# A change to a kernel

A Trainium2 kernel in raw Bass. Each change is traced through the code before it is run; then its result is given, and at the end why.

## The inputs

From the reference program:

~~~python
kernel_name = 'mk_seq_preln_d1_jaxref_r4_c3c013'
~~~

The reference program's inputs, by name, type and shape:

~~~text
L0_attn_x: float32 [4, 2048, 512]
L0_attn_time_maa_k: float32 [1, 1, 512]
L0_attn_time_maa_v: float32 [1, 1, 512]
L0_attn_time_maa_r: float32 [1, 1, 512]
L0_attn_time_maa_g: float32 [1, 1, 512]
L0_attn_time_decay: float32 [32, 1]
L0_attn_time_faaaa: float32 [32, 1]
L0_attn_Wr: float32 [512, 512]
L0_attn_Wk: float32 [512, 512]
L0_attn_Wv: float32 [512, 512]
L0_attn_Wg: float32 [512, 512]
L0_attn_Wo: float32 [512, 512]
L0_attn_gamma: float32 [512]
L0_attn_beta: float32 [512]
L0_ffn_W0: float32 [2048, 512]
L0_ffn_bias0: float32 [2048]
L0_ffn_W1: float32 [512, 2048]
L0_ffn_bias1: float32 [512]
~~~

## The kernel

This version passes the check below. Parts that the changes do not touch are left out, as marked.

~~~python
from contextlib import ExitStack
import numpy as np
import concourse.bass as bass
from concourse import mybir
F32, F16, I32 = mybir.dt.float32, mybir.dt.float16, mybir.dt.int32
ALU = mybir.AluOpType
ACT = mybir.ActivationFunctionType
AX = mybir.AxisListType
P = 128
C = 512
H, N = 32, 16
G = C // P
HID = 2048
Q = 64
BT, NT = 256, 2
NCH = BT // Q
T = 2048
NH = HID // P
UNITS = 16
RING = 5
LN_EPS = 1e-5
GN_EPS = 1e-5 * 144
KS = 2.0 ** 10
ATT_S = 2.0 ** -5
STATE_S = 2.0 ** -7
YG_S = 2.0 ** -1
EXP_BITS = 0x7F800000
RSQRT_MAGIC = 0x5F3759DF
def due(count):
    return not isinstance(count, int) or count > 0
RSQRT_STEPS = 11
# ... lines 32 to 45 left out
PASSES = ((0, 0), (0, 1), (1, 0))
STACK_PER = 16 * 3
K_, R_, V_, G_, O_ = range(5)
ORDER = (K_, R_, V_, G_, O_)
PIECES = 8
PREPARED_AT = (("R1", "V0", "V1", "X1", "G0", "sc1", "G1", "sc2"),
               ("V0", "V1", "X1", "G0", "sc1", "G1", "sc2", "sc3"))
SQRT_BIAS = 0x1FC00000
POW2_PER = 7
def piece(n, place):
    return PIECES * n + PREPARED_AT[n].index(place) if n < 2 and place in PREPARED_AT[n] else None
def rows(t):
    return slice(P * t, P * t + P)
def by_head(ap):
    return ap.rearrange("p (h d) -> p h d", h=H)
def program(nc, ctx, a, consts, x, out, wd, nb):
    def sb(name, shape, dt=F32, own=ctx):
        return own.enter_context(nc.sbuf_tensor(name, shape, dt))
    def ps(name, shape, dt=F32):
        return ctx.enter_context(nc.psum_tensor(name, shape, dt))
    def sem(name):
        return ctx.enter_context(nc.semaphore(name))
# ... lines 68 to 71 left out
    def x_rows(x, n):
        return x[NT * n:NT * n + NT, :, :].rearrange("t p c -> p t c")
    ident = sb("ident", [P, P])
    WT = sb("WT", [P, 5, 2, G, C], F16)
# ... lines 76 to 106 left out
    B = ps("B", [P, C])
# ... lines 108 to 123 left out
    s_vh, s_vl, s_vw, s_vwh, s_vwl, s_kN, s_tg, s_gT = (
        sem(f"s_{v}") for v in ("vh", "vl", "vw", "vwh", "vwl", "kN", "tg", "gT"))
    s_sc, s_am, s_ah, s_al, s_av, s_in, s_kv, s_km, s_S, s_wsf, s_Sh, s_Sl, s_yi, s_y = (
        sem(f"s_{v}") for v in ("sc", "am", "ah", "al", "av", "in", "kv", "km", "S", "wsf", "Sh", "Sl", "yi", "y"))
    s_sq, s_gs, s_gn, s_yn, s_yT, s_af, s_yg, s_ygh, s_ygl, s_Wo, s_x1, s_zero = (
# ... lines 129 to 131 left out
    LN_STEPS = 2 * NT + 2 + RSQRT_STEPS
    LN_PER, GN_PER = 2 + RSQRT_STEPS, 1 + RSQRT_STEPS
# ... lines 134 to 154 left out
    def dve_dx(eng, n):
        eng.wait_ge(s_xT, NT * (n + 1))
        eng.wait_ge(s_carry, n + 1)
        eng.tensor_tensor(dx[:, :, :], xnT[:, :, 0:BT], xnT[:, :, 1:BT + 1], ALU.subtract).then_inc(s_dx, 1)
    def dve_mix(eng, n, m, g):
        if g == 0:
            if m == 0:
                eng.wait_ge(s_dx, n + 1)
            before = 4 * n + m - 1
            if due(before):
                eng.wait_ge(s_ml, before)
        last = eng.scalar_tensor_tensor(out=mixf[:, m % 2, g, :], in0=dx[:, g, :], scalar=maa[:, m, g:g + 1],
                                        in1=xnT[:, g, 1:BT + 1], op0=ALU.mult, op1=ALU.add)
        if g == G - 1:
            last.then_inc(s_mix, 1)
    def act_norm(eng, n):
        eng.wait_ge(s_ln, LN_PER * (n + 1))
        for t in range(NT):
            eng.activation(xa[:, t, :], xa[:, t, :], ACT.Identity, bias=ln_n[:, t:t + 1],
                           scale=ln_r[:, t:t + 1]).then_inc(s_xn, 1)
    def act_xT(eng, n):
        if due(n):
            eng.wait_ge(s_dx, n)
            eng.wait_ge(s_mix, 4 * n)
        eng.wait_ge(s_carry, n + 1)
        for t in range(NT):
            eng.wait_ge(s_X, NT * n + t + 1)
            src = T32 if t else B[:, :]
            eng.activation(xnT[:, :, 1 + P * t:1 + P * t + P], src.rearrange("p (g t) -> p g t", g=G),
                           ACT.Copy).then_inc(s_xT, 1)
    def act_mix_hi(eng, n, m):
        eng.wait_ge(s_mix, 4 * n + m + 1)
        if m >= 2:
            eng.wait_ge((s_pK, s_pR)[m - 2], 2 * n + 2)
        elif due(2 * n):
            eng.wait_ge((s_pV, s_pG)[m], 2 * n)
        eng.activation(mix[:, m % 2, 0, :, :], mixf[:, m % 2, :, :], ACT.Copy).then_inc(s_mh, 1)
    def mix_lo(eng, n, m):
        eng.wait_ge(s_mh, 4 * n + m + 1)
        eng.tensor_tensor(mix[:, m % 2, 1, :, :], mixf[:, m % 2, :, :], mix[:, m % 2, 0, :, :],
                          ALU.subtract).then_inc(s_ml, 1)
    def pe_X(eng, n, t):
        eng.wait_ge(s_xn, NT * n + t + 1)
        dst = T32 if t else B
        for g in range(G):
            tr = eng.transpose(dst[:, rows(g)], xa[:, t, rows(g)], ident[:, :])
        tr.then_inc(s_X, 1)
    def place_of(j):
        if j < RING:
            return ring[:, j, :, :].rearrange("p k e -> p (k e)")
        if j < RING + 2:
            return hT[:, 8 * (j - RING):8 * (j - RING) + 8, :].rearrange("p k t -> p (k t)")
        return x1[:, 1, :, :].rearrange("p t c -> p (t c)").bitcast(F16)
    def raw_piece(j):
        return place_of(j).bitcast(F32)
    def parts_of(j):
        return place_of(j).rearrange("p (k e) -> p k e", k=2)
    def sp_raw(eng, n, j):
        if n == 0:
            source = W0[2 * P * j:2 * P * (j + 1), :]
        else:
            eng.wait_ge(s_stash[j], 16)
            source = W1[:, 2 * P * j:2 * P * (j + 1)]
        source = source.rearrange("(b p) c -> p b c", p=P)
        eng.dma_start(raw_piece(j).rearrange("p (b c) -> p b c", b=2 if n == 0 else G), source).then_inc(s_raw[j], 16)
# ... lines 220 to 237 left out
    def prepare():
# ... lines 239 to 245 left out
        dist, after, same = (tabs[:, Q * k:Q * k + Q] for k in range(3))
# ... lines 247 to 255 left out
        tp = own.enter_context(nc.psum_tensor("tp", [P, 3, 2, C], F32))
        landed = [own.enter_context(nc.semaphore(f"landed{u}")) for u in range(5)]
        s_tab, s_sum, s_all, s_tr, s_hi, s_lo = (
            own.enter_context(nc.semaphore(f"s_{v}")) for v in ("tab", "sum", "all", "tr", "hi", "lo"))
        s_scl = [own.enter_context(nc.semaphore(f"s_scl{u}")) for u in range(5)]
        nq = NT * 8
        def full(u):
            return 16 * G if u in (K_, R_) else 16
        def load(eng, u):
            if u in (K_, R_):
                source = weights[u].rearrange("(b q e) c -> b e q c", b=G, q=4)
                for b in range(G):
                    eng.dma_start(raw[:, u, b, :], source[b]).then_inc(landed[u], 16)
            else:
                eng.dma_start(raw[:, u, :, :], weights[u].rearrange("(b p) c -> p b c", p=P)).then_inc(landed[u], 16)
        def act_square(eng, u):
            eng.wait_ge(landed[u], full(u))
            if due(ORDER.index(u)):
                eng.wait_ge(s_sum, ORDER.index(u))
            eng.activation(junk[:, :], raw[:, u, :, :].rearrange("p b c -> p (b c)"), ACT.Square,
                           accum_out=sums[:, u:u + 1]).then_inc(s_sum, 1)
        def pool_most(eng, u):
            eng.wait_ge(s_sum, ORDER.index(u) + 1)
            eng.partition_all_reduce(sums[:, u:u + 1], sums[:, u:u + 1], P,
                                     bass.bass_isa.ReduceOp.max).then_inc(s_all, 1)
        def dve_scale(eng, u):
            eng.wait_ge(s_all, ORDER.index(u) + 1)
            for k in range(POW2_PER - 1):
                dve_power(eng, k, s_scl[u], 0, sums[:, u:u + 1], rho[:, u:u + 1], scl[:, u:u + 1])
            eng.wait_ge(s_scl[u], POW2_PER - 1)
        def act_hi(eng, u):
            eng.wait_ge(s_scl[u], POW2_PER - 1)
            for half in range(2):
                at = 2 * ORDER.index(u) + half
                eng.wait_ge(s_tr, at + 1)
                eng.activation(WT[:, u, 0, 2 * half:2 * half + 2, :], tp[:, at % 3, :, :], ACT.Identity,
                               scale=scl[:, u:u + 1]).then_inc(s_hi, 1)
        def dve_lo(eng, u):
            for half in range(2):
                at = 2 * ORDER.index(u) + half
                two = slice(2 * half, 2 * half + 2)
                eng.wait_ge(s_hi, at + 1)
                eng.scalar_tensor_tensor(out=WT[:, u, 1, two, :], in0=tp[:, at % 3, :, :], scalar=scl[:, u:u + 1],
                                         in1=WT[:, u, 0, two, :], op0=ALU.mult, op1=ALU.subtract).then_inc(s_lo, 1)
        def act_exps(eng):
            eng.wait_ge(s_n, 8)
            for q in range(nq):
                eng.activation(wmask[:, q, :], dist, ACT.Exp, scale=ep[:, q:q + 1]).then_inc(s_x, 1)
            eng.activation(wb[:, :], wb[:, :], ACT.Exp).then_inc(s_x, 1)
            eng.activation(wk[:, :], wk[:, :], ACT.Exp).then_inc(s_x, 1)
            eng.activation(ws[:, :], ec[:, :], ACT.Exp, scale=-float(Q)).then_inc(s_x, 1)
# ... lines 307 to 392 left out
                                if u == V_:
                                    tr = eng.matmul(dst, src, centring[:, :], start=True, stop=True)
                                else:
                                    tr = eng.transpose(dst, src, ident[:, :])
                        tr.then_inc(s_tr, 1)
            @block.scalar
            def _(eng):
                eng.dma_start(en[:, :], decay.rearrange("h o -> (h o)").partition_broadcast(P)).then_inc(s_tab, 16)
                eng.dma_start(tabs[:, :], consts["tabs"]).then_inc(s_tab, 16)
                eng.dma_start(un[:, :], bonus.rearrange("h o -> (h o)").partition_broadcast(P)).then_inc(s_tab, 16)
                eng.wait_ge(s_tab, 48)
                eng.activation(en[:, :], en[:, :], ACT.Exp).then_inc(s_e0, 1)
                act_norm(eng, 0)
                act_xT(eng, 0)
                act_square(eng, K_)
                act_square(eng, R_)
                act_mix_hi(eng, 0, 0)
                act_hi(eng, K_)
                act_mix_hi(eng, 0, 1)
                act_square(eng, V_)
                act_hi(eng, R_)
                act_square(eng, G_)
                act_hi(eng, V_)
                act_square(eng, O_)
                act_hi(eng, G_)
                act_exps(eng)
                act_hi(eng, O_)
            @block.gpsimd
            def _(eng):
                pool_most(eng, K_)
                pool_most(eng, R_)
                mix_lo(eng, 0, 0)
                mix_lo(eng, 0, 1)
                for u in (V_, G_, O_):
                    pool_most(eng, u)
            @block.vector
            def _(eng):
                for k in range(LN_STEPS):
                    dve_ln(eng, 0, k)
                eng.memset(xnT[:, :, 0:1], 0.0).then_inc(s_carry, 1)
                dve_exponents(eng)
                eng.wait_ge(s_maa, 64)
                dve_dx(eng, 0)
                for m in range(2):
                    for g in range(G):
                        dve_mix(eng, 0, m, g)
                for u in ORDER:
                    dve_scale(eng, u)
                    dve_lo(eng, u)
                dve_tables(eng)
        own.close()
    prepare()
    kT = sb("kT", [P, 2, G, BT], F16)
    rT = sb("rT", [P, 2, G, BT], F16)
    kx = sb("kx", [P, 4, G, BT], F16)
    rx = sb("rx", [P, 4, G, BT], F16)
    vbd = sb("vbd", [P, NT, 2, 2, 2, C // 2], F16)
    kN = sb("kN", [P, 2, G, NT, P], F16)
    vN = sb("vN", [P, NT, 2, 2, C // 2], F16)
    vw32 = sb("vw32", [P, C])
    vw = sb("vw", [P, NT, 2, C], F16)
    gT = sb("gT", [P, G, BT])
    att32 = sb("att32", [P, 2, C])
    att = sb("att", [P, 2, 2, 2 * C], F16)
    kv = sb("kv", [P, C])
    S = sb("S", [P, C])
    Shl = sb("Shl", [P, 2, 2, C], F16)
    yi = sb("yi", [P, C])
    ysq = yi
    y = sb("y", [P, NT, C])
    gn_s, gn_a, gn_r, gn_t = (sb(f"gn_{c}", [P, NT, H]) for c in "sart")
    ygT = sb("ygT", [P, G, BT])
    yg = sb("yg", [P, 2, G, BT], F16)
    f_bn = sb("f_bn", [P, NT, 6])
    f_mv = sb("f_mv", [P, NT, 2])
    fl_a, fl_r, fl_t, fl_n = (sb(f"fl_{c}", [P, NT]) for c in "artn")
    xh = sb("xh", [P, NT, C], F16)
    xT = sb("xT", [P, NT, G, P], F16)
    e16 = sb("e16", [P, NT, C], F16)
    sc = ps("sc", [P, 2, C])
    Y = ps("Y", [P, 2, C])
    F = ps("F", [P, 2, C])
    def in_step(n):
        return n < nb, 1 <= n <= nb, 2 <= n <= nb + 1, n + 1 < nb, 3 <= n <= nb + 2
    def act_piece_square(eng, n, j):
        q = PIECES * n + j
        eng.wait_ge(s_raw[j], 16 * (n + 1))
        if due(q):
            eng.wait_ge(s_psq, q)
        eng.activation(xh[:, :, :].rearrange("p t c -> p (t c)"), raw_piece(j), ACT.Square,
                       accum_out=f_sum[:, q:q + 1]).then_inc(s_psq, 1)
    def pool_piece_most(eng, k):
        if k < 2:
            eng.wait_ge(s_psq, 4 * k + 4)
            most = f_sum[:, 4 * k:4 * k + 4]
        else:
            eng.wait_ge(s_pm, 1)
            most = f_most[:, :]
        eng.partition_all_reduce(most, most, P, bass.bass_isa.ReduceOp.max).then_inc(s_pall, 1)
    def dve_piece_most(eng):
        eng.wait_ge(s_psq, 2 * PIECES)
        eng.tensor_reduce(f_most[:, :], f_sum[:, PIECES:2 * PIECES], AX.X, ALU.max).then_inc(s_pm, 1)
    def dve_piece_scale(eng, k):
        eng.wait_ge(s_pall, k + 1)
        at = slice(4 * k, 4 * k + 4) if k < 2 else slice(PIECES, PIECES + 1)
        most = f_sum[:, at] if k < 2 else f_most[:, :]
        for i in range(POW2_PER):
            dve_power(eng, i, s_pscl, POW2_PER * k, most, f_rho[:, at], f_scl[:, at])
    def piece_scale(q):
        k = q // 4 if q < PIECES else 2
        at = q if q < PIECES else PIECES
        return f_scl[:, at:at + 1], POW2_PER * k + POW2_PER - 1
    def pe_prepare(eng, n, place):
        q = piece(n, place)
        if q is None:
            return
        j = q % PIECES
        eng.wait_ge(s_raw[j], 16 * (n + 1))
        if due(q):
            eng.wait_ge(s_plo, q)
        for i in range(2):
            for b in range(G):
                if n == 0:
                    src = raw_piece(j)[:, C * i + P * b:C * i + P * b + P]
                else:
                    src = raw_piece(j)[:, 2 * P * b + P * i:2 * P * b + P * i + P]
                tr = eng.transpose(F[:, i, rows(b)], src, ident[:, :])
        tr.then_inc(s_ptr, 1)
    def act_prepare(eng, n, place):
        q = piece(n, place)
        if q is None:
            return
        scale, made = piece_scale(q)
        eng.wait_ge(s_pscl, made)
        eng.wait_ge(s_ptr, q + 1)
        eng.wait_ge(s_psq, PIECES * n + q % PIECES + 1)
        eng.activation(parts_of(q % PIECES)[:, :, 0:C], F[:, :, :], ACT.Identity, scale=scale).then_inc(s_phi, 1)
    def dve_prepare(eng, n, place):
        q = piece(n, place)
        if q is None:
            return
        scale, made = piece_scale(q)
        eng.wait_ge(s_pscl, made)
        eng.wait_ge(s_phi, q + 1)
        parts = parts_of(q % PIECES)
        eng.scalar_tensor_tensor(out=parts[:, :, C:2 * C], in0=F[:, :, :], scalar=scale, in1=parts[:, :, 0:C],
                                 op0=ALU.mult, op1=ALU.subtract).then_inc(s_plo, 1)
    def sp_prepared(eng, q):
        eng.wait_ge(s_plo, q + 1)
        j = q % PIECES
        eng.dma_start(wd[q].rearrange("p (k e) -> p k e", k=2), parts_of(j)).then_inc(s_stash[j], 16)
    def pe_project_T(eng, out, w, n, m, half):
        for gg in range(2):
            g = 2 * half + gg
            for i, (a, b) in enumerate(PASSES):
                for kk in range(G):
                    mm = eng.matmul(out[:, gg * BT:(gg + 1) * BT], WT[:, w, a, kk, rows(g)],
                                    mix[:, m % 2, b, kk, :], start=(i == 0 and kk == 0), stop=(i == 2 and kk == G - 1))
        return mm
    def pe_mixed(eng, n, m):
        eng.wait_ge(s_ml, 4 * n + m + 1)
        eng.wait_ge(s_mh, 4 * n + m + 1)
    def pe_K(eng, n, half):
        if due(n):
            eng.wait_ge(s_am, 8 * (n - 1) + 7 + half)
        pe_project_T(eng, sc[:, half, :], K_, n, 0, half).then_inc(s_pK, 1)
    def pe_R(eng, n, half):
        if half == 0:
            if due(n - 1):
                eng.wait_ge(s_x1, NT * (n - 1))
            pe_project_T(eng, B, R_, n, 1, 0).then_inc(s_pR, 1)
        else:
            if due(NCH * n):
                eng.wait_ge(s_km, NCH * n)
            pe_project_T(eng, T32, R_, n, 1, 1).then_inc(s_pR, 1)
    def pe_V(eng, n, t):
        if due(NT * n):
            eng.wait_ge(s_yi if t else s_y, NT * n)
        for i, (a, b) in enumerate(PASSES):
            for kk in range(G):
                mm = eng.matmul(Y[:, t, :], mix[:, 0, a, kk, rows(t)], WT[:, V_, b, kk, :],
                                start=(i == 0 and kk == 0), stop=(i == 2 and kk == G - 1))
        mm.then_inc(s_pV, 1)
    def pe_yT(eng, n):
        p = n - 1
        if n < nb:
            eng.wait_ge(s_kl, 2 * n + 2)
        else:
            eng.wait_ge(s_am, 8 * nb)
        for t in range(NT):
            eng.wait_ge(s_yn, NT * p + t + 1)
            for g in range(G):
                tr = eng.transpose(sc[:, t, rows(g)], y[:, t, rows(g)], ident[:, :])
            tr.then_inc(s_yT, 1)
    def pe_scores(eng, n, c):
        if c == 0:
            eng.wait_ge(s_kx, STACK_PER * (n + 1))
            eng.wait_ge(s_rx, STACK_PER * (n + 1))
            if due(n):
                eng.wait_ge(s_af, G * n)
        for x in range(2):
            if c:
                eng.wait_ge(s_am, 8 * n + 2 * (c - 1) + x + 1)
            for gg in range(2):
                g = 2 * x + gg
                for q in range(4):
                    for p in range(2):
                        head = slice(Q * p, Q * p + Q)
                        mm = eng.matmul(sc[Q * p:Q * p + Q, x, gg * BT + Q * q:gg * BT + Q * q + Q],
                                        kx[head, q, g, Q * c:Q * c + Q], rx[head, q, g, Q * c:Q * c + Q],
                                        start=True, stop=True)
            mm.then_inc(s_sc, 1)
    def pe_att_v(eng, n, t):
        if t:
            eng.wait_ge(s_y, NT * n + 1)
        else:
            eng.wait_ge(s_vl, NT * n + 1)
        eng.wait_ge(s_vbd[t], 64 * (n + 1))
        eng.wait_ge(s_al, 8 * n + 4 * t + 4)
        for q in range(16):
            for i, (a, b) in enumerate(PASSES):
                for cc in range(2):
                    mm = eng.matmul(Y[Q * cc:Q * cc + Q, 0, 2 * N * q:2 * N * (q + 1)],
                                    att[:, cc, a, Q * q:Q * q + Q], vbd[:, t, cc, b, :, N * q:N * q + N],
                                    start=(i == 0), stop=(i == 2))
                    if q == 15 and i == 2:
                        mm.then_inc(s_av, 1)
    def pe_from_state(eng, n, t):
        eng.wait_ge(s_km, NCH * n + 2 * t + 2)
        if n == 0 and t == 0:
            eng.wait_ge(s_zero, 2)
        if due(NCH * n + 2 * t + 1):
            eng.wait_ge(s_Sl, NCH * n + 2 * t + 1)
        for g in range(G):
            for i, (a, b) in enumerate(PASSES):
                for cc in range(2):
                    at = P * t + Q * cc
                    mm = eng.matmul(Y[Q * cc:Q * cc + Q, 1, rows(g)], rT[:, a, g, at:at + Q],
                                    Shl[:, cc, b, rows(g)], start=(i == 0), stop=(i == 2))
                    if g == G - 1 and i == 2:
                        mm.then_inc(s_in, 1)
    def pe_kv(eng, n, t, ahead):
        if t == 0:
            if ahead:
                eng.wait_ge(s_xT, NT * (n + 2))
            else:
                eng.wait_ge(s_rl, 2 * n + 2)
            eng.wait_ge(s_vl, NT * n + 2)
        else:
            eng.wait_ge(s_km, NCH * n + 1)
            eng.wait_ge(s_yi, NT * n + 1)
        eng.wait_ge(s_vwl, NT * n + t + 1)
        eng.wait_ge(s_vwh, NT * n + t + 1)
        eng.wait_ge(s_kN, 16 * (n + 1))
        for g in range(G):
            for i, (a, b) in enumerate(PASSES):
                for cc in range(2):
                    part = slice(Q * cc, Q * cc + Q)
                    dst = Y[:, 1, rows(g)] if cc else T32[:, rows(g)]
                    mm = eng.matmul(dst, kN[part, a, g, t, :], vw[part, t, b, rows(g)],
                                    start=(i == 0), stop=(i == 2))
                    if g == G - 1 and i == 2:
                        mm.then_inc(s_kv, 1)
    def pe_G(eng, n, half, ahead):
        if half == 0:
            pe_mixed(eng, n, 3)
            eng.wait_ge(s_rl, 2 * n + 1)
            if ahead:
                eng.wait_ge(s_xT, NT * (n + 1) + 1)
        else:
            eng.wait_ge(s_gT, 2 * n + 1)
        pe_project_T(eng, B, G_, n, 3, half).then_inc(s_pG, 1)
    def pe_Wo(eng, n, t):
        p = n - 1
        if t == 0:
            if n < nb:
                eng.wait_ge(s_gT, 2 * n + 2)
            if due(p):
                eng.wait_ge(s_x1, NT * p)
        else:
            eng.wait_ge(s_x1, NT * p + 1)
        eng.wait_ge(s_ygl, NT * p + t + 1)
        for i, (a, b) in enumerate(PASSES):
            for kk in range(G):
                mm = eng.matmul(B[:, :], yg[:, a, kk, rows(t)], WT[:, O_, b, kk, :],
                                start=(i == 0 and kk == 0), stop=(i == 2 and kk == G - 1))
        mm.then_inc(s_Wo, 1)
    def pe_up(eng, n, j):
        f = n - 2
        use = UNITS * f + j
        eng.wait_ge(s_w[use % RING], 16 * (use // RING + 1))
        if j == 0:
            eng.wait_ge(s_fx, 16 * (f + 1))
        if j >= 2:
            eng.wait_ge(s_h, NH * f + 2 * (j - 2) + 2)
        elif due(f):
            eng.wait_ge(s_e, NT * (f - 1) + j + 1)
        else:
            eng.wait_ge(s_plo, 2 * PIECES)
        for i in range(2):
            for a in range(2):
                for kk in range(G):
                    mm = eng.matmul(F[:, j % 2, i * BT:(i + 1) * BT],
                                    ring[:, use % RING, i, a * C + kk * P:a * C + (kk + 1) * P], xT[:, :, kk, :],
                                    start=(kk == 0 and a == 0), stop=(kk == G - 1 and a == 1))
        mm.then_inc(s_up, 1)
    def pe_down(eng, f, j):
        use = UNITS * f + 8 + j
        eng.wait_ge(s_w[use % RING], 16 * (use // RING + 1))
        if j == 0:
            eng.wait_ge(s_h, NH * (f + 1))
        for i in range(2):
            k = 2 * j + i
            for t in range(NT):
                for a in range(2):
                    mm = eng.matmul(F[:, t, :], hT[:, k, rows(t)], ring[:, use % RING, i, a * C:(a + 1) * C],
                                    start=(k == 0 and a == 0), stop=(k == NH - 1 and a == 1))
        mm.then_inc(s_dn, 1)
    def pe_step(eng, n):
        att_n, tail, ff, ahead, late = in_step(n)
        if att_n:
            pe_mixed(eng, n, 0)
            pe_K(eng, n, 0)
        if late:
            pe_down(eng, n - 3, 4)
        if att_n:
            pe_K(eng, n, 1)
        if late:
            pe_down(eng, n - 3, 5)
        if att_n:
            pe_mixed(eng, n, 1)
            pe_R(eng, n, 0)
        if late:
            pe_down(eng, n - 3, 6)
        if att_n:
            pe_R(eng, n, 1)
            pe_prepare(eng, n, "R1")
        if late:
            pe_down(eng, n - 3, 7)
        if att_n:
            pe_mixed(eng, n, 2)
            pe_V(eng, n, 0)
            pe_prepare(eng, n, "V0")
        if ff:
            pe_up(eng, n, 0)
        if att_n:
            pe_V(eng, n, 1)
            pe_prepare(eng, n, "V1")
        if ff:
            pe_up(eng, n, 1)
        if tail:
            pe_yT(eng, n)
        if ff:
            pe_up(eng, n, 2)
        if ahead:
            eng.wait_ge(s_rl, 2 * n + 1)
            pe_X(eng, n + 1, 0)
            eng.wait_ge(s_rl, 2 * n + 2)
            pe_X(eng, n + 1, 1)
            pe_prepare(eng, n, "X1")
        if ff:
            pe_up(eng, n, 3)
        if att_n:
            pe_scores(eng, n, 0)
            pe_kv(eng, n, 0, ahead)
            pe_G(eng, n, 0, ahead)
            pe_prepare(eng, n, "G0")
        if ff:
            pe_up(eng, n, 4)
        if att_n:
            pe_scores(eng, n, 1)
            pe_prepare(eng, n, "sc1")
        if ff:
            pe_up(eng, n, 5)
        if att_n:
            pe_G(eng, n, 1, ahead)
            pe_prepare(eng, n, "G1")
        if ff:
            pe_up(eng, n, 6)
        if att_n:
            pe_att_v(eng, n, 0)
            pe_from_state(eng, n, 0)
            pe_scores(eng, n, 2)
            pe_prepare(eng, n, "sc2")
        if ff:
            pe_up(eng, n, 7)
        if tail:
            pe_Wo(eng, n, 0)
        if att_n:
            pe_kv(eng, n, 1, ahead)
        if ff:
            pe_down(eng, n - 2, 0)
        if att_n:
            pe_scores(eng, n, 3)
            pe_prepare(eng, n, "sc3")
        if ff:
            pe_down(eng, n - 2, 1)
        if tail:
            pe_Wo(eng, n, 1)
        if ff:
            pe_down(eng, n - 2, 2)
        if att_n:
            pe_att_v(eng, n, 1)
            pe_from_state(eng, n, 1)
        if ff:
            pe_down(eng, n - 2, 3)
    def dve_lo(eng, projected, dst, half):
        g2 = slice(2 * half, 2 * half + 2)
        return eng.scalar_tensor_tensor(out=dst[:, 1, g2, :], in0=projected.rearrange("p (g t) -> p g t", g=2),
                                        scalar=1.0 / KS, in1=dst[:, 0, g2, :], op0=ALU.mult, op1=ALU.subtract)
    def dve_K_lo(eng, n, half):
        eng.wait_ge(s_kh, 2 * n + half + 1)
        dve_lo(eng, sc[:, half, :], kT, half).then_inc(s_kl, 1)
    def dve_R_lo(eng, n, half):
        eng.wait_ge(s_rh, 2 * n + half + 1)
        dve_lo(eng, T32 if half else B[:, :], rT, half).then_inc(s_rl, 1)
    def dve_variance(eng, n, t):
        eng.wait_ge(s_sq, NT * n + t + 1)
        eng.tensor_reduce(gn_s[:, t, :], by_head(ysq[:, :]), AX.X, ALU.add).then_inc(s_gs, 1)
    def dve_normalize(eng, n, k):
        if k == 0:
            dve_variance(eng, n, 1)
        elif k == 1:
            eng.wait_ge(s_gs, NT * n + NT)
            eng.tensor_scalar(gn_a[:, :, :], gn_s[:, :, :], 1.0 / N, gn_eps[:, 0:1], ALU.mult, ALU.add).then_inc(s_gn, 1)
        elif k < 2 + RSQRT_STEPS:
            at = GN_PER * n + 1
            if k == 2:
                eng.wait_ge(s_gn, at)
            rsqrt_step(eng, k - 2, s_gn, at, gn_a[:, :, :], gn_r[:, :, :], gn_t[:, :, :])
        elif k < 2 + RSQRT_STEPS + NT:
            t = k - 2 - RSQRT_STEPS
            if t == 0:
                eng.wait_ge(s_gn, GN_PER * (n + 1))
            eng.tensor_tensor(by_head(y[:, t, :]), by_head(y[:, t, :]),
                              gn_r[:, t, :].unsqueeze(2).to_broadcast([P, H, N]), ALU.mult).then_inc(s_yn, 1)
    def dve_gated(eng, n):
        eng.wait_ge(s_af, G * (n + 1))
        for t in range(NT):
            eng.tensor_tensor(ygT[:, :, rows(t)], ygT[:, :, rows(t)], gT[:, :, rows(t)], ALU.mult).then_inc(s_yg, 1)
    def dve_residual(eng, n, t):
        eng.wait_ge(s_xr[n % 2], 16 * (n // 2 + 1))
        eng.wait_ge(s_Wo, NT * n + t + 1)
        eng.scalar_tensor_tensor(out=x1[:, n % 2, t, :], in0=B[:, :], scalar=out_scale[:, 0:1],
                                 in1=x1[:, n % 2, t, :], op0=ALU.mult, op1=ALU.add).then_inc(s_x1, 1)
    def dve_carry(eng, n):
        eng.wait_ge(s_mix, 4 * n)
        eng.tensor_scalar(xnT[:, :, 0:1], xnT[:, :, BT:BT + 1], flag[:, n:n + 1], None, ALU.mult).then_inc(s_carry, 1)
    def dve_vw(eng, n, t):
        eng.wait_ge(s_pV, NT * n + t + 1)
        if due(NT * n + t):
            eng.wait_ge(s_vwl, NT * n + t)
        eng.tensor_tensor(by_head(vw32[:, :]), by_head(Y[:, t, :]), wk[:, :].unsqueeze(2).to_broadcast([P, H, N]),
                          ALU.mult).then_inc(s_vw, 1)
    def dve_V_lo(eng, n, t):
        eng.wait_ge(s_vh, NT * n + t + 1)
        for p in range(2):
            last = eng.scalar_tensor_tensor(
                out=vN[:, t, 1, p, :].rearrange("p (q d) -> p q d", d=N),
                in0=Y[:, t, :].rearrange("p (q a d) -> p a q d", a=2, d=N)[:, p], scalar=1.0 / KS,
                in1=vN[:, t, 0, p, :].rearrange("p (q d) -> p q d", d=N), op0=ALU.mult, op1=ALU.subtract)
        last.then_inc(s_vl, 1)
    def dve_weigh(eng, n, c):
        for x in range(2):
            eng.wait_ge(s_sc, 8 * n + 2 * c + x + 1)
            if due(8 * n + 2 * c - 1 + x):
                eng.wait_ge(s_al, 8 * n + 2 * c - 1 + x)
            eng.tensor_tensor(att32[:, x, :], sc[:, x, :], wmask[:, 8 * x:8 * x + 8, :].rearrange("p q i -> p (q i)"),
                              ALU.mult).then_inc(s_am, 1)
    def dve_weights_lo(eng, n, c):
        for x in range(2):
            eng.wait_ge(s_ah, 8 * n + 2 * c + x + 1)
            eng.tensor_tensor(att[:, c % 2, 1, C * x:C * x + C], att32[:, x, :], att[:, c % 2, 0, C * x:C * x + C],
                              ALU.subtract).then_inc(s_al, 1)
    def dve_state(eng, n, c):
        eng.wait_ge(s_kv, NCH * n + c + 1)
        dst = kv[:, :].rearrange("p (g c) -> p g c", g=G)
        src = (Y[:, 1, :] if c % 2 else T32).rearrange("p (g c) -> p g c", g=G)
        mask = headmask[:, :].unsqueeze(1).to_broadcast([P, G, P])
        if c < NCH - 1:
            eng.tensor_tensor(dst, src, mask, ALU.mult).then_inc(s_km, 1)
        else:
            eng.scalar_tensor_tensor(out=dst, in0=src, scalar=flag[:, n + 1:n + 2], in1=mask,
                                     op0=ALU.mult, op1=ALU.mult).then_inc(s_km, 1)
        eng.wait_ge(s_km, NCH * n + c + 1)
        fading = ws
        if c == NCH - 1:
            eng.wait_ge(s_wsf, n + 1)
            fading = wsf
        if due(NCH * n + c):
            eng.wait_ge(s_Sl, NCH * n + c)
        else:
            eng.wait_ge(s_zero, 1)
        for g in range(G):
            last = eng.scalar_tensor_tensor(out=S[:, rows(g)], in0=S[:, rows(g)], scalar=fading[:, g:g + 1],
                                            in1=kv[:, rows(g)], op0=ALU.mult, op1=ALU.add)
        last.then_inc(s_S, 1)
    def dve_gate(eng, n, half):
        eng.wait_ge(s_tg, 2 * n + half + 1)
        g2 = slice(2 * half, 2 * half + 2)
        eng.scalar_tensor_tensor(out=gT[:, g2, :], in0=gT[:, g2, :], scalar=1.0,
                                 in1=B[:, :].rearrange("p (g t) -> p g t", g=2),
                                 op0=ALU.add, op1=ALU.mult).then_inc(s_gT, 1)
    def dve_take_y(eng, n, t):
        eng.wait_ge(s_in, NCH * n + 2 * t + 2)
        eng.wait_ge(s_av, NCH * n + 2 * t + 2)
        if due(NT * n + t):
            eng.wait_ge(s_gs, NT * n + t)
        eng.tensor_tensor(by_head(yi[:, :]), by_head(Y[:, 1, :]), wb[:, :].unsqueeze(2).to_broadcast([P, H, N]),
                          ALU.mult).then_inc(s_yi, 1)
        eng.wait_ge(s_yi, NT * n + t + 1)
        if due(NT * n):
            eng.wait_ge(s_yT, NT * n)
        eng.tensor_tensor(y[:, t, :], Y[:, 0, :], yi[:, :], ALU.add).then_inc(s_y, 1)
    def dve_fln(eng, f):
        eng.wait_ge(s_x1, NT * (f + 1))
        for t in range(NT):
            eng.bn_stats(f_bn[:, t, :], x1[:, f % 2, t, :]).then_inc(s_fbn, 1)
        for t in range(NT):
            eng.wait_ge(s_fbn, 2 * NT * f + t + 1)
            eng.bn_aggr(f_mv[:, t, :], f_bn[:, t, :]).then_inc(s_fbn, 1)
        eng.wait_ge(s_fbn, 2 * NT * (f + 1))
        eng.tensor_scalar(fl_a[:, :], f_mv[:, :, 1], LN_EPS, None, ALU.add).then_inc(s_fln, 1)
        at = LN_PER * f + 1
        eng.wait_ge(s_fln, at)
        for k in range(RSQRT_STEPS):
            rsqrt_step(eng, k, s_fln, at, fl_a[:, :], fl_r[:, :], fl_t[:, :])
        eng.wait_ge(s_fln, at + RSQRT_STEPS)
        eng.scalar_tensor_tensor(out=fl_n[:, :], in0=f_mv[:, :, 0], scalar=-1.0, in1=fl_r[:, :],
                                 op0=ALU.mult, op1=ALU.mult).then_inc(s_fln, 1)
    def dve_e(eng, f):
        eng.wait_ge(s_dn, 8 * (f + 1))
        for t in range(NT):
            if due(NT * (f - 1) + t + 1):
                eng.wait_ge(s_o, NT * (f - 1) + t + 1)
            eng.scalar_tensor_tensor(out=e16[:, t, :], in0=F[:, t, :], scalar=f_rho[:, PIECES:PIECES + 1], in1=b1[:, :],
                                     op0=ALU.mult, op1=ALU.add).then_inc(s_e, 1)
    def dve_step(eng, n):
        att_n, tail, ff, ahead, late = in_step(n)
        if not att_n:
            dve_e(eng, n - 3)
        for k in range(LN_STEPS):
            if ahead:
                dve_ln(eng, n + 1, k)
            if att_n:
                if k < 4:
                    dve_mix(eng, n, 2, k)
                elif k in (6, 13):
                    dve_K_lo(eng, n, (6, 13).index(k))
                if 7 <= k < 11:
                    dve_mix(eng, n, 3, k - 7)
            if tail and k < 2 + RSQRT_STEPS + NT:
                dve_normalize(eng, n - 1, k)
        if att_n:
            mix_lo(eng, n, 2)
            dve_R_lo(eng, n, 0)
            dve_R_lo(eng, n, 1)
            if n == 0:
                dve_piece_scale(eng, 0)
            if n == 1:
                dve_piece_most(eng)
            dve_prepare(eng, n, "R1")
            if late:
                dve_e(eng, n - 3)
            dve_vw(eng, n, 0)
            if ahead:
                dve_carry(eng, n + 1)
            eng.tensor_scalar(wsf[:, :], ws[:, :], flag[:, n + 1:n + 2], None, ALU.mult).then_inc(s_wsf, 1)
            dve_V_lo(eng, n, 0)
            if n == 1:
                dve_piece_scale(eng, 2)
            dve_prepare(eng, n, "V0")
            mix_lo(eng, n, 3)
            dve_vw(eng, n, 1)
            dve_V_lo(eng, n, 1)
            if n == 0:
                dve_piece_scale(eng, 1)
            dve_prepare(eng, n, "V1")
        if tail:
            dve_gated(eng, n - 1)
        if ahead:
            dve_dx(eng, n + 1)
        if att_n:
            dve_prepare(eng, n, "X1")
            dve_weigh(eng, n, 0)
            dve_state(eng, n, 0)
            dve_weights_lo(eng, n, 0)
            dve_gate(eng, n, 0)
            dve_prepare(eng, n, "G0")
            dve_weigh(eng, n, 1)
            if ahead:
                for g in range(2):
                    dve_mix(eng, n + 1, 0, g)
            dve_weights_lo(eng, n, 1)
            dve_prepare(eng, n, "sc1")
            if ahead:
                for g in range(2, G):
                    dve_mix(eng, n + 1, 0, g)
            dve_state(eng, n, 1)
            if ahead:
                mix_lo(eng, n + 1, 0)
            dve_gate(eng, n, 1)
            dve_prepare(eng, n, "G1")
            if ahead:
                for g in range(G):
                    dve_mix(eng, n + 1, 1, g)
            dve_take_y(eng, n, 0)
            dve_weigh(eng, n, 2)
        if ahead:
            mix_lo(eng, n + 1, 1)
        if att_n:
            dve_weights_lo(eng, n, 2)
            dve_prepare(eng, n, "sc2")
            dve_variance(eng, n, 0)
        if tail:
            dve_residual(eng, n - 1, 0)
        if att_n:
            dve_state(eng, n, 2)
            dve_weigh(eng, n, 3)
            dve_weights_lo(eng, n, 3)
            dve_prepare(eng, n, "sc3")
            dve_state(eng, n, 3)
        if tail:
            dve_residual(eng, n - 1, 1)
            dve_fln(eng, n - 1)
        if att_n:
            dve_take_y(eng, n, 1)
    def act_project_hi(eng, projected, at, dst, half, src, made):
        eng.wait_ge(projected, at)
        eng.activation(dst[:, 0, 2 * half:2 * half + 2, :], src.rearrange("p (g t) -> p g t", g=2), ACT.Copy,
                       scale=1.0 / KS).then_inc(made, 1)
    def act_K_hi(eng, n, half):
        if due(n) and half == 0:
            eng.wait_ge(s_kx, STACK_PER * n)
            eng.wait_ge(s_kN, 16 * n)
        act_project_hi(eng, s_pK, 2 * n + half + 1, kT, half, sc[:, half, :], s_kh)
    def act_R_hi(eng, n, half):
        if due(n) and half == 0:
            eng.wait_ge(s_rx, STACK_PER * n)
            eng.wait_ge(s_in, NCH * n)
        act_project_hi(eng, s_pR, 2 * n + half + 1, rT, half, T32 if half else B[:, :], s_rh)
    def act_V_hi(eng, n, t):
        if due(n):
            eng.wait_ge(s_vbd[t], 64 * n)
        eng.wait_ge(s_vw, NT * n + t + 1)
        eng.activation(vN[:, t, 0, :, :].rearrange("p a (q d) -> p a q d", d=N),
                       Y[:, t, :].rearrange("p (q a d) -> p a q d", a=2, d=N), ACT.Copy, scale=1.0 / KS).then_inc(s_vh, 1)
    def act_vw_hi(eng, n, t):
        if due(NCH * n):
            eng.wait_ge(s_kv, NCH * n)
        eng.wait_ge(s_vw, NT * n + t + 1)
        eng.activation(vw[:, t, 0, :], vw32[:, :], ACT.Copy).then_inc(s_vwh, 1)
    def act_gated(eng, n):
        eng.wait_ge(s_yT, NT * (n + 1))
        if due(NT * n):
            eng.wait_ge(s_ygl, NT * n)
        for g in range(G):
            eng.activation(ygT[:, g, :].rearrange("p (t i) -> p t i", t=NT), sc[:, :, rows(g)],
                           ACT.Identity, bias=bet[:, g:g + 1], scale=gam[:, g:g + 1]).then_inc(s_af, 1)
    def act_gated_hi(eng, n):
        if due(NT * n):
            eng.wait_ge(s_Wo, NT * n)
        for t in range(NT):
            eng.wait_ge(s_yg, NT * n + t + 1)
            eng.activation(yg[:, 0, :, rows(t)], ygT[:, :, rows(t)], ACT.Copy).then_inc(s_ygh, 1)
    def act_weights_hi(eng, n, c):
        if due(NCH * n + c - 1):
            eng.wait_ge(s_av, NCH * n + c - 1)
        for x in range(2):
            eng.wait_ge(s_am, 8 * n + 2 * c + x + 1)
            eng.activation(att[:, c % 2, 0, C * x:C * x + C], att32[:, x, :], ACT.Copy).then_inc(s_ah, 1)
    def act_state_hi(eng, n, c):
        eng.wait_ge(s_S, NCH * n + c + 1)
        if due(NCH * n + c):
            eng.wait_ge(s_in, NCH * n + c)
        eng.activation(Shl[:, (c + 1) % 2, 0, :], S[:, :], ACT.Copy).then_inc(s_Sh, 1)
    def act_gate(eng, n, half):
        eng.wait_ge(s_pG, 2 * n + half + 1)
        if due(NT * n):
            eng.wait_ge(s_yg, NT * n)
        eng.activation(gT[:, 2 * half:2 * half + 2, :], B[:, :].rearrange("p (g t) -> p g t", g=2), ACT.Tanh,
                       scale=half_rho_g[:, 0:1]).then_inc(s_tg, 1)
    def act_square(eng, n, t):
        eng.wait_ge(s_y, NT * n + t + 1)
        eng.activation(ysq[:, :], y[:, t, :], ACT.Square).then_inc(s_sq, 1)
    def act_fnorm(eng, f):
        eng.wait_ge(s_fln, LN_PER * (f + 1))
        if due(f):
            eng.wait_ge(s_fx, 16 * f)
        for t in range(NT):
            eng.activation(xh[:, t, :], x1[:, f % 2, t, :], ACT.Identity, bias=fl_n[:, t:t + 1],
                           scale=fl_r[:, t:t + 1]).then_inc(s_xh, 1)
# ... lines 1085 to 1197 left out
    def pool_gated_lo(eng, n):
        for t in range(NT):
            eng.wait_ge(s_ygh, NT * n + t + 1)
            eng.tensor_tensor(yg[:, 1, :, rows(t)], ygT[:, :, rows(t)], yg[:, 0, :, rows(t)],
                              ALU.subtract).then_inc(s_ygl, 1)
    def pool_state_lo(eng, n, c):
        eng.wait_ge(s_Sh, NCH * n + c + 1)
        b = (c + 1) % 2
        eng.tensor_tensor(Shl[:, b, 1, :], S[:, :], Shl[:, b, 0, :], ALU.subtract).then_inc(s_Sl, 1)
    def pool_o(eng, f):
        for t in range(NT):
            eng.wait_ge(s_e, NT * f + t + 1)
            eng.tensor_tensor(x1[:, f % 2, t, :], e16[:, t, :], x1[:, f % 2, t, :], ALU.add).then_inc(s_o, 1)
# ... lines 1211 to 1229 left out
    def sp_weights(eng, use):
        if use >= UNITS * nb:
            return
        gone = use - RING
        if gone >= 0:
            f, i = gone // UNITS, gone % UNITS
            if i < 8:
                eng.wait_ge(s_up, 8 * f + i + 1)
            else:
                eng.wait_ge(s_dn, 8 * f + i - 7)
        eng.dma_start(ring[:, use % RING, :, :], wd[use % UNITS].rearrange("p (k e) -> p k e", k=2)).then_inc(
            s_w[use % RING], 16)
    def sp_stack(eng, dst, src, which, landed):
        for i in range(3):
            eng.dma_start(dst[i:P:4, :, :, :], src[:, PASSES[i][which], :, :]).then_inc(landed, 16)
    def sp_kx(eng, n):
        if due(8 * n):
            eng.wait_ge(s_sc, 8 * n)
        eng.wait_ge(s_kl, 2 * n + 2)
        sp_stack(eng, kx, kT, 0, s_kx)
    def sp_k_tokens(eng, n):
        if due(NCH * n):
            eng.wait_ge(s_kv, NCH * n)
        eng.wait_ge(s_kl, 2 * n + 2)
        eng.dma_start_transpose(kN[:, :, :, :, :].rearrange("p a g t c -> p (a g t) c"),
                                kT[:, :, :, :].rearrange("p a g t -> p (a g t)")).then_inc(s_kN, 16)
    def sp_fx(eng, f):
        eng.wait_ge(s_xh, NT * (f + 1))
        if due(f):
            eng.wait_ge(s_up, 8 * f)
        eng.dma_start_transpose(xT[:, :, :, :].rearrange("p t g c -> p (t g) c"),
                                xh[:, :, :].rearrange("p t c -> p (t c)")).then_inc(s_fx, 16)
    def sp_rx(eng, n):
        eng.wait_ge(s_rl, 2 * n + 2)
        sp_stack(eng, rx, rT, 1, s_rx)
    def sp_vbd(eng, n, t):
        eng.wait_ge(s_vl, NT * n + t + 1)
        if due(NCH * (n - 1) + 2 * t + 2):
            eng.wait_ge(s_av, NCH * (n - 1) + 2 * t + 2)
        for c in range(2):
            for p in range(2):
                eng.dma_start(vbd[Q * p:Q * p + Q, t, c, :, p, :], vN[Q * c:Q * c + Q, t, :, p, :]).then_inc(s_vbd[t], 16)
    def sp_step(eng, n):
        att_n, tail, ff, ahead, late = in_step(n)
        use = UNITS * (n - 2) - 4 + RING - 1
# ... lines 1275 to 1340 left out
        def _(eng):
            eng.wait_ge(s_zero, 3)
            for n in steps:
                sp_step(eng, n)
            eng.wait_ge(s_st, 16 * nb)
        @block.tensor
        def _(eng):
            for n in steps:
                pe_step(eng, n)
        @block.vector
        def _(eng):
            for n in steps:
                dve_step(eng, n)
        @block.scalar
        def _(eng):
            for n in steps:
                act_step(eng, n)
        @block.gpsimd
        def _(eng):
            eng.memset(S[:, :], 0.0).then_inc(s_zero, 1)
            eng.memset(Shl[:, 0, :, :].rearrange("p a c -> p (a c)").bitcast(F32), 0.0).then_inc(s_zero, 1)
            for t in (kx, rx):
                eng.memset(t[:, :, :, :].rearrange("p q g t -> p (q g t)").bitcast(F32), 0.0)
            eng.memset(vbd[:, :, :, :, :, :].rearrange("p t c a b d -> p (t c a b d)").bitcast(F32), 0.0).then_inc(s_zero, 1)
            for n in steps:
                pool_step(eng, n)
def build(nc, a, consts, wd, out):
    tiles = lambda v: v.rearrange("b (t p) c -> (b t) p c", p=P)
    ntok = a["L0_attn_x"].shape[0] * a["L0_attn_x"].shape[1]
    with ExitStack() as ctx:
        program(nc, ctx, a, consts, tiles(a["L0_attn_x"]), tiles(out), wd, ntok // BT)
_INS = ['L0_attn_x', 'L0_attn_time_maa_k', 'L0_attn_time_maa_v', 'L0_attn_time_maa_r', 'L0_attn_time_maa_g',
# ... lines 1373 to 1387 left out
def kernel(**inputs):
# ... lines 1389 to 1392 left out
    for name in _INS:
        v = np.ascontiguousarray(inputs[name])
        arrays[f"in_{name}"] = v
        aps[name] = nc.dram_tensor(f"in_{name}", v.shape, mybir.dt.from_np(v.dtype), kind="ExternalInput").ap()
    for name, v in constants().items():
        v = np.ascontiguousarray(v)
        arrays[f"const_{name}"] = v
        consts[name] = nc.dram_tensor(f"const_{name}", v.shape, mybir.dt.from_np(v.dtype), kind="ExternalInput").ap()
    shape = inputs["L0_attn_x"].shape
    wd = nc.dram_tensor("w_dram", (UNITS, P, 4 * C), F16, kind="Internal").ap()
    out = nc.dram_tensor("out", shape, F32, kind="ExternalOutput").ap()
# ... lines 1404 to 1407 left out
~~~

## The check

Each version is built for the chip and then run in the instruction-level simulator with its race detector on. The run must end, and the outputs must be finite and agree with the reference within bounds. A version can fail by a data race, a semaphore race, a deadlock, NaN or inf, wrong values, a read of memory that it has not written, or a refusal by the build. The simulator fills memory that was never written with NaN and refuses most reads of bytes that still belong to an earlier tile. The race detector takes semaphore waits and drains, with what follows from them, as order. Queue order serves between TensorE's matmuls and transposes, except in the row-tile case below; on another engine it does not order a compute instruction's write after an earlier compute instruction's read, whatever the distance. It also counts as data races, when nothing orders them, two engines on one PSUM bank and 32-partition quadrant, reads included; two matmuls from different row tiles of one tiling mode into one bank and quadrant; and two Pool instructions in which different Q7 cores both read or both write the same 16 partitions, the cores being counted from each operand's start partition. A wait on an engine's compute instruction covers its earlier compute instructions. Most reads of SBUF or PSUM bytes last written under another tensor's name are refused, padding included.

## Change 1, to the kernel above

~~~diff
--- before.py
+++ after.py
@@ -590,18 +590,20 @@
             eng.wait_ge(s_rx, STACK_PER * (n + 1))
             if due(n):
                 eng.wait_ge(s_af, G * n)
-        for x in range(2):
-            if c:
-                eng.wait_ge(s_am, 8 * n + 2 * (c - 1) + x + 1)
+        if c:
+            eng.wait_ge(s_am, 8 * n + 2 * c)
+        for turn in range(2):
             for gg in range(2):
-                g = 2 * x + gg
                 for q in range(4):
                     for p in range(2):
+                        x = (turn + p) % 2
+                        g = 2 * x + gg
                         head = slice(Q * p, Q * p + Q)
                         mm = eng.matmul(sc[Q * p:Q * p + Q, x, gg * BT + Q * q:gg * BT + Q * q + Q],
                                         kx[head, q, g, Q * c:Q * c + Q], rx[head, q, g, Q * c:Q * c + Q],
                                         start=True, stop=True)
-            mm.then_inc(s_sc, 1)
+                        if turn == 1 and gg == 1 and q == 3:
+                            mm.then_inc(s_sc, 1)
     def pe_att_v(eng, n, t):
         if t:
             eng.wait_ge(s_y, NT * n + 1)
~~~

### Trace

1. The diff is one hunk in `pe_scores`.
   - The wait inside the `x` loop, `s_am >= 8n+2(c-1)+x+1`, becomes one wait before the loops, `s_am >= 8n+2c`.
   - The outer loop is now `turn`. The bank index is `x = (turn + p) % 2`, and `g = 2*x + gg` is computed in the innermost loop. This touches PSUM `sc` (2 banks), `kx` and `rx`.
   - The `s_sc` increment moves from after each `x` pass to the matmuls with `turn == 1 and gg == 1 and q == 3`. That condition sits inside the `p` loop.

2. Coverage of the output. For p=0 (partitions 0-63), turn 0 gives x=0 and g=0,1; turn 1 gives x=1 and g=2,3. For p=1 (partitions 64-127), turn 0 gives x=1 and g=2,3; turn 1 gives x=0 and g=0,1. Each (p, x, gg, q) occurs once, 32 matmuls in all, and each writes the same columns `gg*256+64q` from the same `kx`/`rx` slices as before. No score is lost and the indices stay in range.

3. Are two row tiles put into one bank and quadrant? The row tile follows `head`: p=0 contracts rows 0-63 and writes quadrants 0-1, while p=1 contracts rows 64-127 and writes quadrants 2-3. The quadrants are disjoint for every x, so there is no conflict. Every matmul has `start=True, stop=True`. The flag clears bits over the bank and the written quadrants and leaves data alone, as the Trainium skill's PSUM page states, and nothing here accumulates. This closes.

4. Does the merged wait protect the overwrite, and can it deadlock? For c=1, n=0 it asks for `s_am >= 2`, reached by both multiplies of `dve_weigh(0,0)`. For c=3, n=0 it asks for 6. For n=1, c=2 it asks for 12 = 8+4. Both banks have been read before the first matmul. The required multiplies depend only on the `s_sc` increments of call c-1 and on `s_al` values from earlier weights, none of which needs call c. The final value is what the old x=1 pass already required. There is no cycle and no overwrite race here.

5. Count of `s_sc`. At turn 1, gg 1, q 3, the body runs for p=0 and then for p=1, so there are two increments per call and 8 per step. Thresholds such as `eng.wait_ge(s_sc, 8 * n)` in `sp_kx` still match in count. Both increments are on TensorE. The Trainium skill's TensorE page states that matmuls start and complete in program order, so the p=0 increment comes first and no semaphore ambiguity arises.

6. What does each increment cover? The last two matmuls of a call are:
   - p=0, x=1, g=3, q=3, writing `sc[0:64, 1, 448:512]`, first increment;
   - p=1, x=0, g=1, q=3, writing `sc[64:128, 0, 448:512]`, second increment.

   The reader is `dve_weigh`: for x=0, `eng.wait_ge(s_sc, 8 * n + 2 * c + x + 1)` and then a `tensor_tensor` over `sc[:, x, :]`. With n=0, c=0, x=0 the wait is `s_sc >= 1`, met by the p=0 matmul. The read covers all 128 partitions and all 512 columns of bank 0, including `sc[64:128, 0, 448:512]`, whose writer is the next matmul, not covered by value 1.

7. Does another wait order that read? For n=0, c=0, x=0 the `s_al` condition is `due(-1)`, false. Ahead of it on VectorE come `dve_dx(eng, 1)` and `dve_prepare(eng, 0, "X1")`. These depend on earlier transposes, and `X1` is issued on TensorE before `pe_scores(eng, 0, 0)`. For c=1 the `s_al` wait is for 1, produced from scores of c=0. For c=3 the wait is `s_sc >= 7`, again the p=0 increment. None implies completion of the final p=1 matmul. `pe_kv` and later increments are not awaited before the multiply. The gap exists in every call.

8. The x=1 read waits for 2, which covers both last matmuls, so bank 1 is safe. Bank 0 in quadrants 2-3 is also a TensorE write against a VectorE read of one bank and quadrant, a collision as well as a byte race.

9. Stack reads: `sp_kx` waits for `s_sc >= 8n`, the last p=1 increment of the previous step, so overwriting `kx` remains ordered. The left-out parts of `sp_step` and `act_step` do not matter, since the racing VectorE sequence is printed.

10. Forecast: the first `dve_weigh` reads bank 0 on the p=0 increment while the last p=1 matmul into that bank is unordered with it. The missing order is certain on every schedule, and the race detector should report it. Possible wrong scores in 64 columns would be secondary. Counts, deadlock and legality all closed.

Verdict before the run: it fails with a data race (chance of passing: 3 in 100).

### Result

The version failed with a data race.

~~~text
PsumBankConflict: PSUM bank conflict (core 0): DVE READ(sc) and the earlier PE WRITE(sc) both use PSUM bank 2, partitions 64-95, and nothing orders them: the earlier instruction is PE instruction #280 and engine DVE is only synchronized with PE instructions through #279.
Prior Instruction I-2812 :  PE Matmult out=[dt.float32@sc_set+65984:[[1024, 64], [1, 64]]] in=[dt.float16@rx_set+265472:[[4096, 64], [1, 64]], dt.float16@kx_set+265472:[[4096, 64], [1, 64]]] start_tensor_calc=True stop_tensor_calc=True tile_size=(64, 64) tile_position=(64, 64)  update:S[s_sc]++1
Current Instruction I-31558 : DVE TensorTensor wait:S[s_sc]>=1 out=[dt.float32@att32_set:[[1024, 128], [1, 512]]] in=[dt.float32@sc_set:[[1024, 128], [1, 512]], dt.float32@wmask_set:[[1024, 128], [1, 512]]] op=AluOpType.mult  update:S[s_am]++1
~~~

## Trying a fix

Step 6 found this fault: the DVE multiply's `s_sc>=1` covers PE through #279, while #280, at tile_position (64, 64), still writes bank 2, partitions 64-95. The repair must make the bank 0 read in `dve_weigh` await both increments; `turn` stays.

~~~diff
--- before.py
+++ after.py
@@ -857,5 +857,5 @@
     def dve_weigh(eng, n, c):
         for x in range(2):
-            eng.wait_ge(s_sc, 8 * n + 2 * c + x + 1)
+            eng.wait_ge(s_sc, 8 * n + 2 * c + 2)
             if due(8 * n + 2 * c - 1 + x):
                 eng.wait_ge(s_al, 8 * n + 2 * c - 1 + x)
~~~

Both multiplies now wait for the call's last matmul, which covers its earlier ones in both banks. Two increments per call remain, so `sp_kx` still counts correctly. `pe_scores` needs no multiply of its own call, so the later wait closes no cycle, and the next call's increments follow `s_am`. The remaining risk is a left-out reader of `s_sc` or a second fault hidden by the first, which weighs little. Chance of passing: 94 in 100.

The patched version passed the check.

The pass confirms that waiting for both increments orders both bank reads; the patched version was not run on a chip. The patch cures the fault and keeps the new matmul order. It gives up starting the x=0 multiply on the call's first increment. `pe_scores` was another place to mend: issuing p=1 before p=0 in turn 1 would finish bank 0 on the first increment, though no run tested that.

## Why change 1 failed

The deciding rule is in the check: two engines on one PSUM bank and 32-partition quadrant need an order. The Trainium skill's PSUM page agrees: guard by bank × quadrant. Before the change, `mm.then_inc(s_sc, 1)` followed each whole x pass, so value 1 covered bank 0.

A chip has no such order either: an overlap there raises `PSUM_COLLISION` and mostly gives the reader wrong data, and otherwise stale scores are possible.

The trace in hindsight. The forecast before the run of change 1 was right. Step 6 decided it, and step 7 ruled out another order.

Step 4 is false where it says the multiplies "depend only on the `s_sc` increments of call c-1 and on `s_al` values". They also queue behind earlier VectorE work: `dve_weigh(eng, n, 2)` follows `dve_take_y(eng, n, 0)`, which at n=0 waits for `s_in` and `s_av` of 2. Those increments come from matmuls issued before `pe_scores(eng, n, 2)`, so no cycle follows.

The patched version keeps the merged `s_am` wait and the new matmul order, and its pass bears out steps 3 and 5, and the conclusion of step 4, in the simulator. The trace named no second fault, and the run showed none.

To carry over. When matmuls writing several PSUM banks are interleaved and the semaphore increments move with them, list the last writer of each bank × quadrant, and check that every reader of it is ordered after that matmul, by its own wait value or by another wait that it follows, not merely that the increment total is unchanged.
